# A change to a kernel

A Trainium2 kernel in raw Bass. Each change is traced through the code before it is run; then its result is given, and at the end why.

## The kernel

This version passes the check below. Parts that the changes do not touch are left out, as marked.

~~~python
import concourse.bass as bass
from concourse import mybir
from contextlib import ExitStack
def decoder_layer(nc, x_tok, x_T, ctx_tok, ctx_T, W_dtw_T, W_dt_T, b_dt, A_log, W_BC_T, Dp, ln_g, ln_b, W_out_T,
                  gate_kernel, gate_bias, outnorm, router_w, w1, w3, w2, out):
    f32, bf16, i32 = mybir.dt.float32, mybir.dt.bfloat16, mybir.dt.int32
    ALU, ACT, AX = mybir.AluOpType, mybir.ActivationFunctionType, mybir.AxisListType
    ds = bass.ds
    P = 128
    D, T = x_T.shape
    S = 64
    N = A_log.shape[1]
    R = W_dtw_T.shape[1]
    CH = 512
    NCH = T // CH
# ... lines 16 to 18 left out
    BIG = 1.0e30
    NR, RS = 22, 13
    ctx = ExitStack()
    with ctx:
        def sb(name, shape, dt=f32):
            return ctx.enter_context(nc.sbuf_tensor(name, shape, dt))
        def pb(name, shape):
            return ctx.enter_context(nc.psum_tensor(name, shape, f32))
        def sem(name):
            return ctx.enter_context(nc.semaphore(name))
        wdtw = sb("wdtw", [D, R])
        wdt = sb("wdt", [R, D])
        bdt = sb("bdt", [D, 1])
        alog = sb("alog", [D, N])
        Aneg = sb("Aneg", [D, N])
        wbc = sb("wbc", [D, 2 * N])
        dp = sb("dp", [D, 1])
        lng = sb("lng", [D, 1])
        lnb = sb("lnb", [D, 1])
        wout = sb("wout", [D, D])
# ... lines 39 to 41 left out
        ident = sb("ident", [P, P])
        center = sb("center", [P, P])
# ... lines 44 to 46 left out
        proj = sb("proj", [D, 2 * D])
        cvec = sb("cvec", [P, D])
        sel = sb("sel", [96, 2 * N, P], bf16)
        eps5 = sb("eps5", [P, 1])
        PAD = CH
        xT = sb("xT", [D, T])
# ... lines 53 to 61 stand in the diff
        h = sb("h", [D, DEPTH, CH])
        c_sb = sb("c_sb", [D, DEPTH, CH])
        hc = sb("hc", [D, DEPTH, CH])
        y_sb = sb("y_sb", [D, CH])
        p_sb = sb("p_sb", [P, TB, D])
        xbuf = sb("xbuf", [P, TB, D])
# ... lines 68 to 77 left out
        x1_st = sb("x1_st", [P, TB, D])
        x1T_st = sb("x1T_st", [D, CH])
        cT_st = sb("cT_st", [D, CH])
        x1_all = sb("x1_all", [P, NCH + 1, TB, D])
        x1T_all = sb("x1T_all", [D, T + PAD])
# ... lines 83 to 95 left out
        maskT = sb("maskT", [P, S])
        onorm = sb("onorm", [P, D])
        x2_st = y_sb[:].rearrange("p (b d) -> p b d", b=TB)
        x1c = sb("x1c", [P, TB, D])
        x1Tc = sb("x1Tc", [D, CH])
        cTc = sb("cTc", [D, CH])
        V1 = sb("V1", [P, TB * H, S // 2 + 1])
        lmask, Dm, Cm, mb = (v[:, 0:2].rearrange("p a c -> p (a c)") for v in (u, h, c_sb, hc))
        rs = sb("rs", [P, TB * H])
        rinv = sb("rinv", [P, TB * H])
        hsum = sb("hsum", [P, TB * H])
        vsum = sb("vsum", [P, TB * H])
        vlog = sb("vlog", [P, TB * H])
        vrs = sb("vrs", [P, TB * H])
# ... lines 110 to 118 stand in the diff
        REG = T + P
        NTIL = K2 * T // P + E
        NTAB = NTIL + 1
        SPARE = NTAB - K2 * T // P
        ROW = D + 2
# ... lines 124 to 126 left out
        w1_sb = decay[:, 0:E * F].rearrange("p (e f) -> p e f", e=E)
        w3_sb = dx[:, 0:E * F].rearrange("p (e f) -> p e f", e=E)
# ... lines 129 to 148 left out
        kstep = sb("kstep", [P, E, T // P])
        kcmp = sb("kcmp", [P, E, T // P])
# ... lines 151 to 159 left out
        tge, tw = (v[:].rearrange("p a c -> p (a c)")[:, 0:NTAB * E].rearrange("p (n e) -> p n e", e=E) for v in (u, c_sb))
# ... lines 161 to 171 left out
        y0_all = decay[:, 0:T]
        y1_all = dx[:, 0:T]
        last_st, last_mv, last_lv, last_rs = (st, st2), (mv, mv2), (lv, lv2), (rstd, rstd2)
        last_nm = sb("last_nm", [P, 2, TB])
        x2_all = xT
        w1_flat = decay[:, 0:E * F]
        w3_flat = dx[:, 0:E * F]
        w2_flat = x1T_all[:, 0:E * F]
        xg_dram = nc.dram_tensor("xg_dram", (E * REG + SPARE * P, ROW), f32, kind="Internal").ap()
        y2_dram = nc.dram_tensor("y2_dram", (K2 * T + (E + SPARE) * P, D), f32, kind="Internal").ap()
        y_blocks = y2_dram[0:K2 * T].rearrange("(k c b p) d -> k p c b d", k=K2, p=P, b=TB)
        v4 = "p (b d) -> p b d"
        m_dram = nc.dram_tensor("m_dram", (NG, P), f32, kind="Internal").ap()
        pa = pb("pa", [P, 2, CH])
        pB = pb("pB", [P, 2, CH])
        pC = pb("pC", [P, 2, CH])
        py = pb("py", [P, CH])
        pq = pb("pq", [P, CH])
# ... lines 190 to 196 stand in the diff
        s_b1, s_b2, s_b3, s_b4 = sem("s_b1"), sem("s_b2"), sem("s_b3"), sem("s_b4")
        B_ready, C_ready, a_ready, C_copied = sem("B_ready"), sem("C_ready"), sem("a_ready"), sem("C_copied")
        u_done, h_done, hc_done, y_acc = sem("u_done"), sem("h_done"), sem("hc_done"), sem("y_acc")
        y_copied, p_done, p_copied, st_done = sem("y_copied"), sem("p_done"), sem("p_copied"), sem("st_done")
        mv_done, lv_done, rs_done, z_done = sem("mv_done"), sem("lv_done"), sem("rs_done"), sem("z_done")
# ... lines 202 to 204 left out
        x1T_done, x1T_copied, g_done, g_copied = sem("x1T_done"), sem("x1T_copied"), sem("g_done"), sem("g_copied")
        ld_chunk, ld_ctx, x1_kept, x1T_kept = sem("ld_chunk"), sem("ld_ctx"), sem("x1_kept"), sem("x1T_kept")
        s_reset = sem("s_reset")
        s_bc = sem("s_bc")
# ... lines 209 to 217 left out
        up_done, sil_done, mul_done, hT_tr, hT_cp, dn_done, y_cp, y_out = (
            sem("up_done"), sem("sil_done"), sem("mul_done"), sem("hT_tr"), sem("hT_cp"), sem("dn_done"), sem("y_cp"),
# ... lines 220 to 229 left out
                                                                     sem("vsum_done"), sem("vlog_done"), sem("vrs_done"))
        sc_done, zb_done, mvb_done, lvb_done, rsb_done, x2_done = (sem("sc_done"), sem("zb_done"), sem("mvb_done"),
                                                                   sem("lvb_done"), sem("rsb_done"), sem("x2_done"))
        x2T_done, x2T_copied, lg_done, lg_copied, x2_kept, x2T_kept = (sem("x2T_done"), sem("x2T_copied"),
                                                                       sem("lg_done"), sem("lg_copied"),
# ... lines 235 to 241 stand in the diff
        block = ctx.enter_context(nc.Block())
        @block.sync
        def _(sp):
# ... lines 245 to 260 stand in the diff
            sp.dma_start(rw[:], router_w).then_inc(ld_f, 16)
            def keep(c):
                sp.wait_ge(x1_done, c + 1)
                sp.dma_start(x1_all[:, ds(c, 1)].rearrange("p c b d -> p (c b) d"), x1_st[:]).then_inc(x1_kept, 16)
                sp.wait_ge(x1T_copied, c + 1)
                close_wait(sp)
                sp.dma_start(x1T_all[:, ds(c * CH, CH)], x1T_st[:]).then_inc(x1T_kept, 16)
            with sp.Fori(0, NCH) as c:
                sp.wait_ge(xc_done, c + 1)
                sp.dma_start(xbuf[:], x_blocks[:, ds(c, 1)].rearrange("p c b d -> p (c b) d")).then_inc(ld_chunk, 16)
                keep(c)
                sp.wait_ge(g_done, c + 1 + ONE)
                sp.dma_start(cT_st[:], ctx_T[:, ds(c * CH, CH)]).then_inc(ld_ctx, 16)
            keep(NCH)
            sp.wait_ge(x1_kept, 16 * (NCH + 1) + ONE)
            sp.wait_ge(x1T_kept, 16 * (NCH + 1) + ONE)
# ... lines 277 to 280 left out
            sp.wait_ge(a_ready, NCH * N + 2)
            sp.dma_start(w1_sb, w1.rearrange("e d f -> d e f")).then_inc(ld_f, 16)
            sp.wait_ge(u_done, NCH * N + 1)
# ... lines 284 to 286 left out
            def load_m(c, again=True):
                if again:
                    sp.wait_ge(lm1, c)
                    close_wait(sp)
                for j in range(2):
                    sp.dma_start(mb.rearrange("p (m s) -> p m s", s=S)[64 * j:64 * j + 64],
                                 m_v[j, ds(c, 1)].broadcast_to([64, TB * H, S])).then_inc(b_mb, 16)
            def load_T(c, again=True):
                if again:
                    sp.wait_ge(qk_done, c)
                    close_wait(sp)
                sp.dma_start(x1Tc[:], x1T_all[:, ds(c * CH + CH, CH)]).then_inc(b_x1T, 16)
                sp.dma_start(cTc[:], ctx_T[:, ds(c * CH, CH)]).then_inc(b_x1T, 16)
            def load_v(c, again=True):
                if again:
                    sp.wait_ge(av_done, c)
                    close_wait(sp)
                for b in range(TB):
                    sp.dma_start(V1[:, H * b:H * b + H, 0:S // 2],
                                 c_blocks[:, ds(c, 1), b].rearrange("p c (h e) -> p (c h) e", h=H)).then_inc(b_v, 16)
            def load_x1(c, again=True):
                if again:
                    sp.wait_ge(zb_done, c)
                    close_wait(sp)
                sp.dma_start(x1c[:], x1_all[:, ds(c + 1, 1)].rearrange("p c b d -> p (c b) d")).then_inc(b_x1, 16)
            def keep_x2(c):
                sp.wait_ge(x2_done, c + 1)
                close_wait(sp)
# ... lines 315 to 345 left out
            def load_x(q, slot):
                i = 4 * q + slot
                row = sp.value_load(rowt[0:1, ds(i, 1)], min_val=0, max_val=E * REG + (SPARE - 1) * P)
                sp.wait_ge(xT_tr, i - 3 + 4)
                close_wait(sp)
                sp.dma_start(xin[:, slot % 4], xg_dram[ds(row, P), 0:D]).then_inc(x_in[slot % 4], 16)
            def load_meta(q, slot):
                i = 4 * q + slot
                row = sp.value_load(rowt[0:1, ds(i, 1)], min_val=0, max_val=E * REG + (SPARE - 1) * P)
                sp.wait_ge(y_out[slot % 4], 16 * (q + slot // 4 + 1))
                close_wait(sp)
                sp.dma_start(meta[:, slot % 4], xg_dram[ds(row, P), D:ROW]).then_inc(m_in[slot % 4], 16)
            sp.wait_ge(tab_done, 2)
            load_x(0, 0)
            with sp.Fori(0, NTIL // 4) as it:
                for r in range(4):
                    i = it * 4 + r
                    load_x(it, r + 1)
                    load_meta(it, r)
# ... lines 365 to 367 left out
                sp.dma_start(y0_all[:, c * CH:(c + 1) * CH].rearrange(v4, b=TB), y_blocks[0][:, c]).then_inc(y_in[c], 16)
            for c in range(NCH):
                sp.wait_ge(fz, c + 1)
                sp.dma_start(out_blocks[:, c], y1_all[:, c * CH:(c + 1) * CH].rearrange(v4, b=TB)).then_inc(s_out, 16)
            sp.wait_ge(s_out, 16 * NCH)
# ... lines 373 to 396 stand in the diff
                pool.wait_ge(s_proj, 1)
                nc.gpsimd.tensor_tensor(xc[:], xbuf[:], cvec[:].unsqueeze(1).to_broadcast([P, TB, D]),
                                        ALU.add).then_inc(xc_done, 1)
            with pool.Fori(0, NCH) as c:
                for n in range(N):
                    k = c * N + n
                    if n == 1:
                        residual(c)
                    pool.wait_ge(h_done, k + 1 + 2)
                    pool.wait_ge(C_copied, k + 1)
                    pool.wait_ge(y_acc, k + 1)
                    nc.gpsimd.tensor_tensor(hc[:, n % DEPTH], h[:, n % DEPTH], c_sb[:, n % DEPTH],
                                            ALU.mult).then_inc(hc_done, 1)
            residual(NCH)
            pool.wait_ge(hc_done, NCH * N + DEPTH)
            pool.wait_ge(y_acc, NCH * N + 4)
# ... lines 413 to 415 left out
            nc.gpsimd.memset(V1[:, :, S // 2:], 1.0).then_inc(g_const, 1)
# ... lines 417 to 422 left out
            nc.gpsimd.memset(fence[:, 0:P:S], -BIG).then_inc(g_const, 1)
            imprecise = dict(allow_small_or_imprecise_dtypes=True)
            nc.gpsimd.iota(rank[:], pattern=[[-1, E]], base=E, channel_multiplier=0, **imprecise).then_inc(g_const, 1)
            nc.gpsimd.iota(regbase[:], pattern=[[REG, E]], base=0, channel_multiplier=0, **imprecise).then_inc(g_const, 1)
            nc.gpsimd.iota(carry[:], pattern=[[REG, E]], base=0, channel_multiplier=0, **imprecise).then_inc(g_const, 1)
            nc.gpsimd.iota(destf[:], pattern=[[T, K2], [P, TB]], base=0, channel_multiplier=1,
                           **imprecise).then_inc(g_const, 1)
            nc.gpsimd.iota(kstep[:], pattern=[[0, E], [P, T // P]], base=0, channel_multiplier=0,
                           **imprecise).then_inc(g_const, 1)
            nc.gpsimd.iota(tix[:], pattern=[[1, NTAB]], base=0, channel_multiplier=0, **imprecise).then_inc(g_const, 1)
            nc.gpsimd.iota(pcol[:], pattern=[[0, 1]], base=0, channel_multiplier=1, **imprecise).then_inc(g_const, 1)
            nc.gpsimd.iota(zrow[:, :, D].bitcast(i32), pattern=[[P, E + SPARE]], base=K2 * T,
                           channel_multiplier=1).then_inc(g_const, 1)
            nc.gpsimd.affine_select(out=tri_s[:], in_=tri_s[:], compare_op=ALU.is_gt, fill=0.0, base=0,
                                    pattern=[[1, P]], channel_multiplier=-1).then_inc(g_const, 1)
            nc.gpsimd.affine_select(out=tri[:], in_=tri[:], compare_op=ALU.is_ge, fill=0.0, base=0,
                                    pattern=[[1, P]], channel_multiplier=-1).then_inc(g_const, 1)
            pool.wait_ge(g_const, 20)
            nc.gpsimd.memset(tri[0:S, S:P], 0.0).then_inc(g_const, 1)
            pool.wait_ge(g_const, 21)
            for j in range(2):
                nc.gpsimd.affine_select(out=maskT[S * j:S * j + S], in_=maskT[S * j:S * j + S], compare_op=ALU.is_ge,
                                        fill=-BIG, base=0, pattern=[[1, S]],
                                        channel_multiplier=-1).then_inc(g_const, 1)
# ... lines 447 to 455 left out
            def start_mask(c):
                pool.wait_ge(b_mb, 32 * c + 32)
                pool.wait_ge(D_done, c + ONE)
                nc.gpsimd.tensor_tensor(lmask.rearrange("p (m s) -> p m s", s=S), maskT[:].unsqueeze(1).to_broadcast(v16),
                                        mb.rearrange("p (m s) -> p m s", s=S), ALU.subtract).then_inc(lm1, 1)
            def send_rows(c):
                pool.wait_ge(rows_done, c + 1 + ONE)
                pool.wait_ge(idx_done, c + 1)
                close_wait(pool)
# ... lines 465 to 472 left out
            with pool.Fori(0, NCH - 3) as c:
# ... lines 474 to 482 left out
            def scatter(q, slot):
# ... lines 484 to 486 left out
                close_wait(pool)
# ... lines 488 to 490 left out
            with pool.Fori(0, NTIL // 4) as it:
                for r in range(4):
                    scatter(it, r)
            for c in range(NCH):
                pool.wait_ge(y_in[c], 32)
                tok = slice(c * CH, (c + 1) * CH)
# ... lines 497 to 526 stand in the diff
            def project(c, half):
                pe.wait_ge(y_copied, c + 1)
                if half == 1:
                    pe.wait_ge(st_done, 2 * c + 1)
                    pe.wait_ge(p_copied, 2 * c + 1)
                else:
# ... lines 533 to 536 left out
                last.then_inc(p_done, 1)
            def transposes(c):
# ... lines 539 to 541 left out
                for b in range(TB):
                    last = nc.tensor.transpose(pq[:, b * P:(b + 1) * P], x1_st[:, b], ident[:])
                last.then_inc(x1T_done, 1)
            def gate_products(c):
                pe.wait_ge(x1T_copied, c + 1)
                pe.wait_ge(ld_ctx, 16 * (c + 1))
                for b in range(TB):
                    o = pq[:, b * 2 * H:(b + 1) * 2 * H]
                    nc.tensor.matmul(o, x1T_st[:, b * P:(b + 1) * P], gk[:, 0], start=True, stop=False)
                    last = nc.tensor.matmul(o, cT_st[:, b * P:(b + 1) * P], gkv[:], start=False, stop=True)
                last.then_inc(g_done, 1)
# ... lines 553 to 561 left out
            def sum_state(k, m):
                pe.wait_ge(hc_done, k - LAG + 1 + DEPTH)
                nc.tensor.matmul(py[:], ident[:], hc[:, m % DEPTH], start=False, stop=(m == N - 1)).then_inc(y_acc, 1)
            pe.wait_ge(hc_done, DEPTH)
            nc.tensor.matmul(py[:], ident[:], hc[:, DEPTH - 1], start=True, stop=False)
            with pe.Fori(0, NCH) as c:
                for n in range(N):
# ... lines 569 to 575 left out
                    if n == LAG:
                        pe.wait_ge(y_copied, c + 1)
                        close_wait(pe)
# ... lines 579 to 589 left out
            nc.tensor.transpose(pC[:, 0, 0:P], g_sb[:], ident[:]).then_inc(gate_step, 1)
            pe.wait_ge(gate_step, 5)
            nc.tensor.transpose(pC[:, 1, 0:P], mrow[:], ident[:]).then_inc(gate_step, 1)
            pe.wait_ge(E_ready, 1)
            HD = D // H
# ... lines 595 to 666 left out
            def up(q, slot):
# ... lines 668 to 671 left out
                close_wait(pe)
                lhs = xgT[:, slot % 4]
                nc.tensor.matmul(pa[:, slot % 2], lhs, w1_flat[:, ds(eo, F)], start=True, stop=True)
                nc.tensor.matmul(pB[:, slot % 2], lhs, w3_flat[:, ds(eo, F)], start=True, stop=True).then_inc(up_done, 1)
            def turn_h(q, slot):
                i = 4 * q + slot
                pe.wait_ge(mul_done, i + 1 + 2)
                pe.wait_ge(hT_cp, i + ONE)
# ... lines 680 to 682 left out
            def down(q, slot):
                i = 4 * q + slot
                eo = pe.value_load(eoff[0:1, ds(i, 1)], **tiles)
                pe.wait_ge(hT_cp, i + 1 + ONE)
                pe.wait_ge(y_cp, i - 1 + 2)
                close_wait(pe)
                o = (pC[:, 1] if slot % 2 else py[:])[:, 0:D]
                for f in range(FB):
                    last = nc.tensor.matmul(o, hT[:, slot % 2, f * P:(f + 1) * P], w2_flat[:, ds(eo + f * D, D)],
                                            start=(f == 0), stop=(f == FB - 1))
                last.then_inc(dn_done, 1)
            def turn_x(q, slot):
# ... lines 695 to 697 left out
                nc.tensor.transpose(pq[:, 0:P], xin[:, slot % 4], ident[:]).then_inc(xT_tr, 1)
            pe.wait_ge(x_in[0], 16)
            nc.tensor.transpose(pq[:, 0:P], xin[:, 0], ident[:]).then_inc(xT_tr, 1)
# ... lines 701 to 705 left out
            with pe.Fori(0, (NTIL - 4) // 4) as it:
                for r in range(4):
                    i = it * 4 + 1 + r
                    up(it, r + 2)
                    turn_x(it, r + 3)
                    turn_h(it, r + 1)
                    down(it, r)
# ... lines 713 to 715 left out
                if i + 2 < NTIL:
                    turn_x(0, i + 2)
                turn_h(0, i)
                down(0, i - 1)
            down(0, NTIL - 1)
# ... lines 721 to 747 stand in the diff
                copy_c(n)
            def tail(c, n):
                if n == 1:
                    act.wait_ge(y_acc, c * N + 4)
                    act.wait_ge(p_done, 2 * c + ONE)
                    nc.scalar.copy(y_sb[:], py[:]).then_inc(y_copied, 1)
                if n in (4, 6):
                    half = (n - 4) // 2
                    act.wait_ge(p_done, 2 * c + half + 1 + ONE)
                    act.wait_ge(z_done, c + ONE)
                    act.wait_ge(st_done, 2 * c + half + 1)
                    nc.scalar.copy(p_sb[:, 2 * half:2 * half + 2], pq[:].rearrange("p (b e) -> p b e", b=2)[:, :, 0:D]
                                   ).then_inc(p_copied, 1)
                if n == 7:
                    act.wait_ge(mv_done, c + 1 + ONE)
                    act.wait_ge(z_done, c + ONE)
                    nc.scalar.activation(lv[:], mv[:, :, 1], ACT.Ln, bias=eps5[:]).then_inc(lv_done, 1)
                    act.wait_ge(lv_done, c + 1)
                    nc.scalar.activation(rstd[:], lv[:], ACT.Exp, scale=-0.5).then_inc(rs_done, 1)
                if n == 10:
                    act.wait_ge(mv2_done, c + 1)
                    nc.scalar.activation(lv2[:], mv2[:, :, 1], ACT.Ln, bias=eps5[:]).then_inc(lv2_done, 1)
                    act.wait_ge(lv2_done, c + 1)
                    nc.scalar.activation(rstd2[:], lv2[:], ACT.Exp, scale=-0.5).then_inc(rs2_done, 1)
                if n == 13:
                    act.wait_ge(x1T_done, c + 1 + ONE)
                    act.wait_ge(x1T_kept, 16 * c + ONE)
                    nc.scalar.copy(x1T_st[:], pq[:]).then_inc(x1T_copied, 1)
            with act.Fori(0, NCH) as c:
                for n in range(N):
                    k = c * N + n
                    nxt = ds(c * CH, CH) if n < N - 2 else ds(c * CH + CH, CH)
                    act.wait_ge(h_done, k + 1 + 2)
                    decay_exp((n + 2) % N, nxt)
                    act.wait_ge(C_ready, k + 3)
                    act.wait_ge(hc_done, k + 3)
# ... lines 784 to 790 left out
            nc.scalar.activation(gabs[:].rearrange(v3, h=H), fg, ACT.Abs).then_inc(act_step, 1)
            act.wait_ge(act_step, 1)
            nc.scalar.activation(gexp[:], gabs[:], ACT.Exp, scale=-1.0).then_inc(act_step, 1)
            act.wait_ge(act_step, 2)
            nc.scalar.activation(glog[:], gexp[:], ACT.Ln, bias=1.0).then_inc(act_step, 1)
            act.wait_ge(gate_step, 7)
            nc.scalar.activation(floor_[:], nlog[:], ACT.Exp, scale=-1.0).then_inc(E_ready, 1)
            def attend_round(c, front=True, middle=True, back=True):
                if back:
                    act.wait_ge(x2T_done, c + ONE)
                    nc.scalar.copy(x2T_st[:], pq[:]).then_inc(x2T_copied, 1)
                if front:
                    act.wait_ge(lm2, c + 2 + ONE)
                    act.wait_ge(C_done, c + 1 + ONE)
                    nc.scalar.activation(Dm, lmask, ACT.Exp).then_inc(D_done, 1)
                if middle:
                    act.wait_ge(cen_done, c + 1)
                    nc.scalar.activation(sq[:], cen[:], ACT.Square).then_inc(sq_done, 1)
                    act.wait_ge(vsum_done, c + 1)
                    nc.scalar.activation(vlog[:], vsum[:], ACT.Ln, scale=float(H) / D, bias=eps5[:]).then_inc(vlog_done, 1)
                    act.wait_ge(vlog_done, c + 1)
                    nc.scalar.activation(vrs[:], vlog[:], ACT.Exp, scale=-0.5).then_inc(vrs_done, 1)
                if back:
                    act.wait_ge(r_step, NR * (c - 1) + RS)
                    nc.scalar.activation(share[:, 1], share[:, 0], ACT.Exp).then_inc(r_exp, 1)
                    act.wait_ge(sc_sem, 128 * (c - 1) + 16)
                    nc.scalar.copy(x2r[:, 0, :, 0:D], x2_st[:])
                    nc.scalar.copy(x2r[:, 1, :, 0:D], x2_st[:]).then_inc(rows_done, 1)
                if middle:
                    act.wait_ge(mvb_done, c + 1)
                    nc.scalar.activation(lv[:], mv[:, :, 1], ACT.Ln, bias=eps5[:]).then_inc(lvb_done, 1)
                    act.wait_ge(lvb_done, c + 1)
                    nc.scalar.activation(rstd[:], lv[:], ACT.Exp, scale=-0.5).then_inc(rsb_done, 1)
# ... lines 824 to 829 left out
            def gate_act(q, slot):
# ... lines 831 to 833 left out
                nc.scalar.activation(sil[:, slot % 2], pa[:, slot % 2], ACT.Silu).then_inc(sil_done, 1)
            def copy_hT(q, slot):
# ... lines 836 to 838 left out
                nc.scalar.copy(hT[:, slot % 2], pC[:, 0]).then_inc(hT_cp, 1)
            def weigh(q, slot):
# ... lines 841 to 845 left out
                nc.scalar.activation(yt[:, slot % 4], o, ACT.Copy, scale=meta[:, slot % 4, 1:2]).then_inc(y_cp, 1)
# ... lines 847 to 849 left out
            with act.Fori(0, (NTIL - 4) // 4) as it:
                for r in range(4):
                    i = it * 4 + 1 + r
                    gate_act(it, r + 2)
                    copy_hT(it, r + 1)
                    weigh(it, r)
# ... lines 856 to 866 left out
            def scale_rows(c):
                act.wait_ge(fnm, c + 1)
                act.wait_ge(res_done, c + 1)
                for b in range(TB):
                    rows = slice((c * TB + b) * D, (c * TB + b + 1) * D)
                    last = nc.scalar.activation(y1_all[:, rows], y0_all[:, rows], ACT.Identity,
                                                scale=last_rs[c % 2][:, b:b + 1], bias=last_nm[:, c % 2, b:b + 1])
                last.then_inc(fz, 1)
            for c in range(NCH):
# ... lines 876 to 878 left out
                nc.scalar.activation(last_lv[c % 2][:], last_mv[c % 2][:, :, 1], ACT.Ln, bias=eps5[:]).then_inc(flv, 1)
                act.wait_ge(flv, c + 1)
                nc.scalar.activation(last_rs[c % 2][:], last_lv[c % 2][:], ACT.Exp, scale=-0.5).then_inc(frs, 1)
                if c:
                    scale_rows(c - 1)
# ... lines 884 to 891 stand in the diff
            nc.vector.tensor_scalar(diag_dp[:], ident[:], dp[:], None, ALU.mult)
            nc.vector.tensor_copy(proj[:, D:2 * D], ident[:])
            nc.vector.tensor_tensor(gkv[:], gk[:, 1], gk[:, 2], ALU.add).then_inc(s_setup_pe, 1)
            dve.wait_ge(s_aexp, 1)
            nc.vector.tensor_scalar(Aneg[:], Aneg[:], -1.0, -1e-27, ALU.mult, ALU.min).then_inc(s_A, 2)
# ... lines 897 to 933 stand in the diff
                if n == 1:
                    dve.wait_ge(g_done, c + ONE)
                    nc.vector.tensor_tensor(gates[:, ds(c, 1)].rearrange("p c b g -> p (c b) g"),
                                            pq[:, 0:TB * 2 * H].rearrange("p (b g) -> p b g", b=TB),
                                            gbias[:].unsqueeze(1).to_broadcast([P, TB, 2 * H]),
                                            ALU.add).then_inc(g_copied, 1)
                if n in (4, 6):
                    half = (n - 4) // 2
                    dve.wait_ge(p_done, 2 * c + half + 1 + ONE)
                    dve.wait_ge(mv_done, c + ONE)
# ... lines 944 to 946 left out
                if n == 7:
                    dve.wait_ge(st_done, 2 * c + 2)
                    close_wait(dve)
                    for b in range(TB):
                        last = nc.vector.bn_aggr(mv[:, b], st[:, b])
                    last.then_inc(mv_done, 1)
                if n == 8:
# ... lines 954 to 956 left out
                    for b in range(TB):
                        last = nc.vector.scalar_tensor_tensor(z[:, b], p_sb[:, b], rstd[:, b:b + 1], xc[:, b],
                                                              ALU.mult, ALU.add)
                    last.then_inc(z_done, 1)
                if n == 9:
                    dve.wait_ge(z_done, c + 1 + ONE)
# ... lines 963 to 965 left out
                if n == 10:
                    dve.wait_ge(st2_done, c + 1)
                    close_wait(dve)
# ... lines 969 to 971 left out
                if n == 11:
                    dve.wait_ge(rs2_done, c + 1)
                    dve.wait_ge(x1_kept, 16 * c + ONE)
                    dve.wait_ge(x1T_done, c + ONE)
# ... lines 976 to 979 left out
            with dve.Fori(0, NCH) as c:
                for n in range(N):
# ... lines 982 to 984 left out
                    dve.wait_ge(h_done, k + 1)
# ... lines 986 to 988 left out
                    dve.wait_ge(hc_done, k + 1)
                    nc.vector.tensor_tensor_scan(h[:, n % DEPTH], pa[:, n % 2], u[:, n % DEPTH], 0.0, ALU.mult,
                                                 ALU.add).then_inc(h_done, 1)
# ... lines 992 to 999 left out
            nc.vector.scalar_tensor_tensor(lfg[:].rearrange(v3, h=H), gv[:, :, H:2 * H], 0.0, glog[:].rearrange(v3, h=H),
                                           ALU.min, ALU.subtract).then_inc(gate_step, 1)
            dve.wait_ge(gate_step, 2)
            nc.vector.tensor_copy(cs_sb[:], pq[:, 0:NG])
            nc.vector.tensor_tensor(g_sb[:].rearrange(v3, h=H), gv[:, :, 0:H], pq[:, 0:NG].rearrange(v3, h=H),
                                    ALU.subtract).then_inc(gate_step, 1)
            dve.wait_ge(gate_step, 4)
            nc.vector.tensor_tensor_scan(mrow[:], fence[:], pC[:, 0, 0:P], 0.0, ALU.add, ALU.max).then_inc(gate_step, 1)
# ... lines 1008 to 1010 left out
            nc.vector.tensor_tensor(nlog[:], cs_sb[:], pC[:, 1, 0:NG], ALU.add).then_inc(gate_step, 1)
            dve.wait_ge(E_ready, 1)
            HD = D // H
# ... lines 1014 to 1024 left out
            def weights(c):
                dve.wait_ge(D_done, c + 1 + ONE)
                dve.wait_ge(qk_done, c + 1)
                scale = float(HD) ** -0.5
# ... lines 1029 to 1103 left out
            def route(c, part):
# ... lines 1105 to 1108 left out
                if 1 <= part <= 10:
                    k, what = (part - 1) // 5, (part - 1) % 5
                    src = rest[:] if k else lgc[:]
# ... lines 1112 to 1273 left out
            def add_rows(c):
                tok = slice(c * CH, (c + 1) * CH)
# ... lines 1276 to 1346 left out
~~~

## The check

Each version is built for the chip and then run in the instruction-level simulator with its race detector on. The run must end, and the outputs must be finite and agree with the reference within bounds. A version can fail by a data race, a semaphore race, a deadlock, NaN or inf, wrong values, a read of memory that it has not written, or a refusal by the build. The simulator fills memory that was never written with NaN and refuses most reads of bytes that still belong to an earlier tile.

## Change 1, to the kernel above

~~~diff
--- before.py
+++ after.py
@@ -53,9 +53,7 @@
         dx = sb("dx", [D, T + PAD])
         decay = sb("decay", [D, T + PAD])
         bcs = sb("bcs", [96, T + PAD], bf16)
-        dt_sb = sb("dt_sb", [R, CH])
-        bc32 = sb("bc32", [2 * N, CH])
-        res1 = sb("res1", [2 * N, CH])
+        b3t = sb("b3t", [2 * N, 2, CH], bf16)
         DEPTH = 4
         LAG = 2
         u = sb("u", [D, DEPTH, CH])
@@ -110,9 +108,11 @@
         hv = sb("hv", [P, TB * H, S // 2])
         cen = sb("cen", [P, TB * H, S // 2])
         sq = sb("sq", [P, TB * H, S // 2])
-        flat3 = lambda v: v[:].rearrange("p a b -> p (a b)")
-        pabs, pexp, plog, prel = flat3(hv), flat3(cen), flat3(sq), flat3(x1c)
-        delta = x1Tc[:]
+        flat = lambda v: v[:].rearrange("p a b -> p (a b)") if len(v.shape) == 3 else v[:]
+        pabs, pexp, plog, prel = (hv, x1Tc), (cen, cTc), (sq, x1T_st), (x1c, x1_st)
+        pabs, pexp, plog, prel = ([flat(v) for v in pair] for pair in (pabs, pexp, plog, prel))
+        dt_sb = h[0:R, 0:2]
+        res1 = c_sb[0:2 * N, 0:2]
         E, F = w1.shape[0], w1.shape[2]
         FB = F // P
         K2 = 2
@@ -190,7 +190,8 @@
         ld_w, ld_x, ld_g = sem("ld_w"), sem("ld_x"), sem("ld_g")
         s_memset, s_const, s_const2 = sem("s_memset"), sem("s_const"), sem("s_const2")
         s_setup_pe, s_proj, s_aexp = sem("s_setup_pe"), sem("s_proj"), sem("s_aexp")
-        s_A = sem("s_A")
+        s_A, s_ident = sem("s_A"), sem("s_ident")
+        LW = 7
         s_dtp, s_dts, s_pre, s_bcp = sem("s_dtp"), sem("s_dts"), sem("s_pre"), sem("s_bcp")
         s_abs, s_ex, s_log, s_rel, s_dl, s_dx, s_dec = (sem("s_abs"), sem("s_ex"), sem("s_log"), sem("s_rel"),
                                                         sem("s_dl"), sem("s_dx"), sem("s_dec"))
@@ -235,7 +236,7 @@
                                                                        sem("x2_kept"), sem("x2T_kept"))
         ld_f = sem("ld_f")
         ONE = 1
-        primed = (hT_cp, s_dts, s_b2, s_abs, s_rel, s_pre, s_dl, z_done, g_done, p_done, x1T_kept, x1_kept, x1T_done, mv_done,
+        primed = (hT_cp, z_done, g_done, p_done, x1T_kept, x1_kept, x1T_done, mv_done,
                   lm2, C_done, hv_done, lg_copied, x2_kept, r_exp, D_done, x2T_done, rows_done)
         def close_wait(engine):
             engine.sem_inc(passed, 1)
@@ -245,16 +246,18 @@
             for started in primed:
                 sp.sem_inc(started, ONE)
             sp.sem_inc(mul_done, 2)
-            sp.sem_inc(h_done, 2)
+            for two_back in (h_done, s_dts, s_b2, s_abs, s_rel, s_pre, s_b4):
+                sp.sem_inc(two_back, 2)
             sp.sem_inc(dn_done, 1)
             sp.sem_inc(y_cp, 2)
             sp.sem_inc(xT_tr, 4)
-            for dst, src in ((wdtw[:], W_dtw_T), (wdt[:], W_dt_T), (bdt[:], b_dt), (alog[:], A_log),
-                             (wbc[:], W_BC_T), (dp[:], Dp), (lng[:], ln_g), (lnb[:], ln_b), (wout[:], W_out_T),
+            sp.dma_start(xT[:, 0:T // 2], x_T[:, 0:T // 2]).then_inc(ld_x, 16)
+            for dst, src in ((wdtw[:], W_dtw_T), (wbc[:], W_BC_T), (wdt[:], W_dt_T), (bdt[:], b_dt)):
+                sp.dma_start(dst, src).then_inc(ld_x, 16)
+            for dst, src in ((alog[:], A_log), (dp[:], Dp), (lng[:], ln_g), (lnb[:], ln_b), (wout[:], W_out_T),
                              (gk[:], gate_kernel.rearrange("(s p) g -> p s g", p=P)),
                              (gbias[:], gate_bias.broadcast_to([P, 2 * H]))):
                 sp.dma_start(dst, src).then_inc(ld_w, 16)
-            sp.dma_start(xT[:, :], x_T).then_inc(ld_x, 16)
             sp.dma_start(xbuf[:], x_blocks[:, 0]).then_inc(ld_chunk, 16)
             sp.dma_start(cT_st[:], ctx_T[:, 0:CH]).then_inc(ld_ctx, 16)
             sp.dma_start(onorm[:], outnorm.broadcast_to([P, D])).then_inc(ld_f, 16)
@@ -373,24 +376,43 @@
         @block.gpsimd
         def _(pool):
             nc.gpsimd.memset(ident[:], 0.0).then_inc(s_memset, 1)
+            nc.gpsimd.memset(eps5[:], 1e-5).then_inc(s_ident, 1)
+            pool.wait_ge(s_memset, 1)
+            nc.gpsimd.affine_select(out=ident[:], in_=ident[:], compare_op=ALU.not_equal, fill=1.0, base=0,
+                                    pattern=[[-1, P]], channel_multiplier=1).then_inc(s_ident, 1)
+            pool.wait_ge(s_ident, 2)
+            nc.gpsimd.tensor_scalar(center[:], ident[:], -1.0 / D, None, ALU.add).then_inc(s_ident, 1)
             nc.gpsimd.memset(sel[:], 0.0).then_inc(s_memset, 1)
-            nc.gpsimd.memset(eps5[:], 1e-5).then_inc(s_const, 1)
+            def spread_and_split(it, r):
+                c = 2 * it + r
+                tok = ds(c * CH, CH)
+                pool.wait_ge(s_dl, c + 1)
+                pool.wait_ge(s_b4, c + 2)
+                close_wait(pool)
+                nc.gpsimd.tensor_tensor(dx[:, tok], decay[:, tok], xT[:, tok], ALU.mult).then_inc(s_dx, 1)
+                pool.wait_ge(s_b3, c + 1)
+                pool.wait_ge(s_dx, c + 1)
+                close_wait(pool)
+                nc.gpsimd.tensor_tensor(bcs[64:96, tok], res1[:, r], b3t[:, r], ALU.subtract).then_inc(s_b4, 1)
+            pool.wait_ge(ld_x, 96)
+            with pool.Fori(0, NCH // 2) as it:
+                for r in range(2):
+                    spread_and_split(it, r)
+            pool.wait_ge(s_b4, NCH + 2)
             pool.wait_ge(s_memset, 2)
-            nc.gpsimd.affine_select(out=ident[:], in_=ident[:], compare_op=ALU.not_equal, fill=1.0, base=0,
-                                    pattern=[[-1, P]], channel_multiplier=1).then_inc(s_const, 1)
             for part in range(3):
-                pool.wait_ge(s_const, 2 + part)
+                if part:
+                    pool.wait_ge(s_const, part)
                 v = sel[2 * N * part:2 * N * (part + 1), :, :]
                 nc.gpsimd.affine_select(out=v, in_=v, compare_op=ALU.not_equal, fill=1.0, base=0,
                                         pattern=[[-1, 2 * N], [0, P]], channel_multiplier=1).then_inc(s_const, 1)
-            pool.wait_ge(s_const, 5)
+            pool.wait_ge(s_const, 3)
             nc.gpsimd.memset(dx[:, T:], 0.0).then_inc(s_const, 1)
             nc.gpsimd.memset(decay[:, T:], 0.0).then_inc(s_const, 1)
-            pool.wait_ge(s_const, 7)
+            nc.gpsimd.memset(hc[:, DEPTH - LAG:], 0.0).then_inc(hc_done, DEPTH)
+            pool.wait_ge(s_const, 5)
+            pool.wait_ge(hc_done, DEPTH)
             nc.gpsimd.memset(bcs[:, T:], 0.0).then_inc(s_const, 1)
-            pool.wait_ge(s_const, 8)
-            nc.gpsimd.tensor_scalar(center[:], ident[:], -1.0 / D, None, ALU.add).then_inc(s_const, 1)
-            nc.gpsimd.memset(hc[:, DEPTH - LAG:], 0.0).then_inc(hc_done, DEPTH)
             def residual(c):
                 pool.wait_ge(ld_chunk, 16 * (c + 1))
                 pool.wait_ge(z_done, c + ONE)
@@ -497,30 +519,41 @@
                 nc.gpsimd.tensor_tensor(x2_all[:, tok], x2_all[:, tok], y1_all[:, tok], ALU.add).then_inc(res_done, 1)
         @block.tensor
         def _(pe):
+            def rank_product(c, r):
+                pe.wait_ge(s_dts, c + 1)
+                close_wait(pe)
+                nc.tensor.matmul(pa[0:R, r], wdtw[:], xT[:, ds(c * CH, CH)], start=True, stop=True).then_inc(s_dtp, 1)
+            def bc_delta(c, r):
+                pe.wait_ge(s_b2, c + 1)
+                close_wait(pe)
+                nc.tensor.matmul(pC[0:2 * N, r], wbc[:], xT[:, ds(c * CH, CH)], start=True, stop=True).then_inc(s_bcp, 1)
+                pe.wait_ge(s_dts, c + 1 + 2)
+                pe.wait_ge(s_abs, c + 1)
+                pe.wait_ge(s_rel, c + 1)
+                nc.tensor.matmul(pB[:, r], wdt[:], dt_sb[:, r], start=True, stop=True).then_inc(s_pre, 1)
+            pe.wait_ge(ld_x, 96)
+            rank_product(0, 0)
+            with pe.Fori(0, NCH // 2 - 1) as it:
+                for r in range(2):
+                    rank_product(2 * it + r + 1, (r + 1) % 2)
+                    bc_delta(2 * it + r, r)
+            rank_product(NCH - 1, 1)
+            bc_delta(NCH - 2, 0)
+            bc_delta(NCH - 1, 1)
             pe.wait_ge(s_setup_pe, 1)
             nc.tensor.matmul(pq[:, 0:D], center[:], gw[:], start=True, stop=True)
             nc.tensor.matmul(pq[:, D:2 * D], lnb_rep[:], wout[:], start=True, stop=True).then_inc(s_const2, 1)
             pe.wait_ge(s_proj, 1)
-            pe.wait_ge(ld_x, 16)
-            with pe.Fori(0, NCH) as c:
-                x_c = xT[:, ds(c * CH, CH)]
-                pe.wait_ge(s_dts, c + ONE)
-                close_wait(pe)
-                nc.tensor.matmul(pa[0:R, 0], wdtw[:], x_c, start=True, stop=True).then_inc(s_dtp, 1)
-                pe.wait_ge(s_b2, c + ONE)
-                close_wait(pe)
-                nc.tensor.matmul(pa[0:2 * N, 1], wbc[:], x_c, start=True, stop=True).then_inc(s_bcp, 1)
-                pe.wait_ge(s_dts, c + 1 + ONE)
-                pe.wait_ge(s_abs, c + ONE)
-                pe.wait_ge(s_rel, c + ONE)
-                nc.tensor.matmul(pB[:, 0], wdt[:], dt_sb[:], start=True, stop=True).then_inc(s_pre, 1)
             def spread(k, n, tok):
                 nc.tensor.matmul(pB[:, n % 2], sel[:, n, :], bcs[:, tok], start=True, stop=True).then_inc(B_ready, 1)
             def spread_c(k, n, tok):
                 nc.tensor.matmul(pC[:, n % 2], sel[:, N + n, :], bcs[:, tok], start=True, stop=True).then_inc(C_ready, 1)
-            pe.wait_ge(s_b4, NCH)
-            pe.wait_ge(s_pre, NCH + ONE)
-            pe.wait_ge(s_rel, NCH + ONE)
+            pe.wait_ge(s_b4, NCH + 2)
+            pe.wait_ge(s_b2, NCH + 2)
+            pe.wait_ge(s_abs, NCH + 2)
+            pe.wait_ge(s_rel, NCH + 2)
+            pe.wait_ge(s_dec, 1)
+            pe.wait_ge(s_const, 6)
             for n in range(2):
                 spread(n, n, slice(0, CH))
                 spread_c(n, n, slice(0, CH))
@@ -721,27 +754,38 @@
         @block.scalar
         def _(act):
             nc.scalar.preload_act_table_set("natural_log_exp_and_others")
-            act.wait_ge(ld_w, 16 * 11)
+            act.dma_start(xT[:, T // 2:], x_T[:, T // 2:]).then_inc(ld_x, 16)
+            def copy_rank(c, r):
+                act.wait_ge(s_dtp, c + 1)
+                act.wait_ge(s_pre, c + 1)
+                nc.scalar.copy(dt_sb[:, r], pa[0:R, r]).then_inc(s_dts, 1)
+            def softplus(c, r):
+                act.wait_ge(s_pre, c + 1 + 2)
+                act.wait_ge(s_rel, c + 1 + 2)
+                nc.scalar.activation(pabs[r], pB[:, r], ACT.Abs, bias=bdt[:]).then_inc(s_abs, 1)
+                act.wait_ge(s_abs, c + 1 + 2)
+                nc.scalar.activation(pexp[r], pabs[r], ACT.Exp, scale=-1.0).then_inc(s_ex, 1)
+                act.wait_ge(s_ex, c + 1)
+                nc.scalar.activation(plog[r], pexp[r], ACT.Ln, bias=1.0).then_inc(s_log, 1)
+            copy_rank(0, 0)
+            with act.Fori(0, NCH // 2 - 1) as it:
+                for r in range(2):
+                    copy_rank(2 * it + r + 1, (r + 1) % 2)
+                    softplus(2 * it + r, r)
+            copy_rank(NCH - 1, 1)
+            softplus(NCH - 2, 0)
+            softplus(NCH - 1, 1)
+            act.wait_ge(ld_w, 16 * LW)
             nc.scalar.activation(Aneg[:], alog[:], ACT.Exp).then_inc(s_aexp, 1)
-            with act.Fori(0, NCH) as c:
-                act.wait_ge(s_dtp, c + 1)
-                act.wait_ge(s_pre, c + ONE)
-                nc.scalar.copy(dt_sb[:], pa[0:R, 0]).then_inc(s_dts, 1)
-                act.wait_ge(s_rel, c + 1 + ONE)
-                nc.scalar.activation(pabs, pB[:, 0], ACT.Abs, bias=bdt[:]).then_inc(s_abs, 1)
-                act.wait_ge(s_abs, c + 1 + ONE)
-                nc.scalar.activation(pexp, pabs, ACT.Exp, scale=-1.0).then_inc(s_ex, 1)
-                act.wait_ge(s_ex, c + 1)
-                act.wait_ge(s_dl, c + ONE)
-                nc.scalar.activation(plog, pexp, ACT.Ln, bias=1.0).then_inc(s_log, 1)
             def decay_exp(n, tok):
                 close_wait(act)
                 nc.scalar.activation(pa[:, n % 2], decay[:, tok], ACT.Exp, scale=Aneg[:, n:n + 1]).then_inc(a_ready, 1)
             def copy_c(n):
                 nc.scalar.copy(c_sb[:, n % DEPTH], pC[:, n % 2]).then_inc(C_copied, 1)
-            act.wait_ge(s_dec, NCH)
+            act.wait_ge(s_dec, 1)
             act.wait_ge(s_A, 2)
-            act.wait_ge(s_b2, NCH + ONE)
+            act.wait_ge(s_b4, NCH + 2)
+            act.wait_ge(s_const, 6)
             for n in range(2):
                 decay_exp(n, slice(0, CH))
                 act.wait_ge(C_ready, n + 1)
@@ -884,8 +928,32 @@
             scale_rows(NCH - 1)
         @block.vector
         def _(dve):
-            dve.wait_ge(ld_w, 16 * 11)
-            dve.wait_ge(s_const, 9)
+            def split(c, r):
+                tok = ds(c * CH, CH)
+                dve.wait_ge(s_bcp, c + 1)
+                close_wait(dve)
+                nc.vector.tensor_copy(bcs[0:32, tok], pC[0:2 * N, r]).then_inc(s_b1, 1)
+                dve.wait_ge(s_pre, c + 1 + 2)
+                nc.vector.tensor_scalar(prel[r], pB[:, r], bdt[:], 0.0, ALU.add, ALU.max).then_inc(s_rel, 1)
+                dve.wait_ge(s_b1, c + 1)
+                dve.wait_ge(s_b4, c + 1)
+                close_wait(dve)
+                nc.vector.tensor_tensor(res1[:, r], pC[0:2 * N, r], bcs[0:32, tok], ALU.subtract).then_inc(s_b2, 1)
+                dve.wait_ge(s_b2, c + 1 + 2)
+                nc.vector.tensor_copy(b3t[:, r], res1[:, r]).then_inc(s_b3, 1)
+                dve.wait_ge(s_rel, c + 1 + 2)
+                dve.wait_ge(s_log, c + 1)
+                close_wait(dve)
+                nc.vector.tensor_tensor(decay[:, tok], prel[r], plog[r], ALU.add).then_inc(s_dl, 1)
+                dve.wait_ge(s_b3, c + 1)
+                close_wait(dve)
+                nc.vector.tensor_copy(bcs[32:64, tok], b3t[:, r]).then_inc(s_bc, 1)
+            dve.wait_ge(ld_x, 96)
+            with dve.Fori(0, NCH // 2) as it:
+                for r in range(2):
+                    split(2 * it + r, r)
+            dve.wait_ge(ld_w, 16 * LW)
+            dve.wait_ge(s_ident, 3)
             dve.sem_inc(y_acc, 2)
             nc.vector.tensor_scalar(gw[:], wout[:], lng[:], None, ALU.mult)
             nc.vector.tensor_copy(lnb_rep[:], lnb[:].to_broadcast([D, P]))
@@ -897,37 +965,13 @@
             dve.wait_ge(s_const2, 1)
             nc.vector.tensor_copy(proj[:, 0:D], pq[:, 0:D])
             nc.vector.tensor_copy(cvec[:], pq[:, D:2 * D]).then_inc(s_proj, 1)
-            dve.wait_ge(ld_x, 16)
-            with dve.Fori(0, NCH) as c:
-                tok = ds(c * CH, CH)
-                dve.wait_ge(s_bcp, c + 1)
-                close_wait(dve)
-                nc.vector.tensor_copy(bcs[0:32, tok], pa[0:2 * N, 1]).then_inc(s_b1, 1)
-                dve.wait_ge(s_pre, c + 1 + ONE)
-                nc.vector.tensor_scalar(prel, pB[:, 0], bdt[:], 0.0, ALU.add, ALU.max).then_inc(s_rel, 1)
-                dve.wait_ge(s_b1, c + 1)
-                nc.vector.tensor_tensor(res1[:], pa[0:2 * N, 1], bcs[0:32, tok], ALU.subtract).then_inc(s_b2, 1)
-                dve.wait_ge(s_rel, c + 1 + ONE)
-                dve.wait_ge(s_log, c + 1)
-                nc.vector.tensor_tensor(delta, prel, plog, ALU.add).then_inc(s_dl, 1)
-                dve.wait_ge(s_b2, c + 1 + ONE)
-                close_wait(dve)
-                nc.vector.tensor_copy(bcs[32:64, tok], res1[:]).then_inc(s_b3, 1)
-                dve.wait_ge(s_dl, c + 1 + ONE)
-                nc.vector.tensor_tensor(dx[:, tok], delta, xT[:, tok], ALU.mult).then_inc(s_dx, 1)
-                dve.wait_ge(s_b3, c + 1)
-                close_wait(dve)
-                nc.vector.tensor_copy(bc32[:], bcs[32:64, tok]).then_inc(s_bc, 1)
-                dve.wait_ge(s_dx, c + 1)
-                nc.vector.memset(delta.rearrange("p (b s) -> p b s", s=S)[:, :, 0:1], BIG).then_inc(s_reset, 1)
-                dve.wait_ge(s_reset, c + 1)
-                close_wait(dve)
-                nc.vector.tensor_copy(decay[:, tok], delta).then_inc(s_dec, 1)
-                dve.wait_ge(s_bc, c + 1)
-                nc.vector.tensor_tensor(bcs[64:96, tok], res1[:], bc32[:], ALU.subtract).then_inc(s_b4, 1)
+            dve.wait_ge(s_dx, NCH)
+            dve.wait_ge(s_dl, NCH)
+            dve.wait_ge(s_bc, NCH)
+            nc.vector.memset(decay[:, 0:T:S], BIG).then_inc(s_dec, 1)
             def product(n, tok):
                 nc.vector.tensor_tensor(u[:, n % DEPTH], dx[:, tok], pB[:, n % 2], ALU.mult).then_inc(u_done, 1)
-            dve.wait_ge(s_dx, NCH)
+            dve.wait_ge(s_const, 6)
             dve.wait_ge(B_ready, 1)
             product(0, slice(0, CH))
             def tail(c, n):
~~~

### Trace

1. Hunks in order.
- Buffers: `dt_sb`, `bc32`, `res1` (2 KiB each) go; `b3t` [2N, 2, CH] bf16 (2 KiB) comes.
- Scratch: `pabs/pexp/plog/prel` become pairs over `hv,x1Tc`, `cen,cTc`, `sq,x1T_st`, `x1c,x1_st`; `dt_sb` is a view of `h`, `res1` of `c_sb`.
- Semaphores: `s_ident` added; `LW = 7`; `s_dl` loses its priming; `s_dts, s_b2, s_abs, s_rel, s_pre, s_b4` are primed by 2.
- sp: half of `xT` and four weights go on `ld_x`, seven loads on `ld_w`.
- pool: `ident`/`center` come first, then the `dx` product and the third bf16 part, then `sel` and the pads.
- pe, act, dve: the setup loop is two-slotted, over `pa`, `pB`, `pC` banks 0 and 1. dve ends with one strided `memset` of `decay`.

2. Load counts. `ld_x`: first half of `xT`, then `wdtw, wbc, wdt, bdt`, is 5 on sp; act adds 1. That is 6 × 16 = 96, the number waited for by pe, dve and pool, so no partial count is used. `ld_w`: `alog, dp, lng, lnb, wout, gk, gbias` is 7, equal to `LW`. act reads `bdt` after `s_pre`, which pe raises after its own wait for 96. Both halves of `xT` meet at `T // 2`.

3. Does priming race with real increments? A wait for 1 or 2 must be met by sp alone. `s_dts`: `copy_rank(0)` needs `s_dtp` 1, and `rank_product(0)` needs `s_dts` 1, so sp went first. `s_pre`: its first real increment needs `s_dts` 3, hence `copy_rank(0)`, hence `s_pre` 1. `s_b2`: the first real one needs `s_bcp` 1, hence `s_b2` 1. `s_rel` and `s_abs` real ones follow `s_pre` 3, and pe passed `s_abs` 1 and `s_rel` 1 before that matmul. `s_b4`: pool itself waits for `c + 2` = 2 before its first. Every priming is ordered first.

4. `pa` and `dt_sb`. `rank_product(c)` waits `s_dts >= c+1`: c=0,1 pass on priming, c=2 needs 3, meaning `copy_rank(0)` has read bank 0. `copy_rank(c)` waits `s_pre >= c+1`: c=2 needs 3, so matmul 0 has read `dt_sb[:, 0]`. Delta matmul c waits `s_dts >= c+3`, so copy c is done. Each slot is reused only after its reader two chunks back.

5. `pB`. Matmul c waits `s_abs >= c+1` and `s_rel >= c+1`; at c=2 both readers of chunk 0 are done. Do act and dve read one bank together, which the Trainium skill's PSUM page calls a collision? dve goes at `s_pre >= c+3`; act's `Abs` also waits `s_rel >= c+3`, meaning dve's read of chunk c has ended. They are serial.

6. `pC`. The matmul waits `s_b2 >= c+1`; at c=2 the subtraction of chunk 0 has read bank 0, and the copy to `bcs[0:32]` was earlier, through `s_b1`. No act access exists in this phase.

7. Removed wait: act's `s_dl` before writing `plog`. Can `Ln` of chunk c overwrite `plog[r]` while dve still adds chunk c-2? act has waited `s_rel >= c+3`, an increment attached to a dve instruction that follows that add in the queue. The skill calls VectorE strict FIFO, apart from dependent reads overtaking a write's visibility. Here only the finish of an older read matters. The kept code signals `gw`, `lnb_rep` and `diag_dp` through the later `s_setup_pe`, the same chain for writes. The read is over when `Ln` starts.

8. dve's own reads after writes in `split`: `bcs[0:32]` has `s_b1 >= c+1`; `res1` has `s_b2 >= c+3`; `prel` has `s_rel >= c+3`; `b3t` has `s_b3 >= c+1`. On act, `pabs` has `s_abs >= c+3` and `pexp` has `s_ex >= c+1`. All waits name the immediate producer of the same chunk.

9. `res1` and `b3t` against pool. dve waits `s_b4 >= c+1` before writing `res1[:, r]`: c=2 needs 3, which is pool's chunk 0. `b3t` is written later still. pool reads after `s_b3 >= c+1`, whose instruction waited on `s_b2`. Covered in both directions.

10. The pool operands: `res1` (fp32) and `b3t` (bf16) both start at partition 0, the output `bcs[64:96]` at 64, all in SBUF. GpSimd may not touch PSUM and does not. Is an output on other partitions legal there? The Trainium skill does not say plainly; each core owns 16 partitions for ordinary compute. It remains a small doubt; starts are at quadrant boundaries. The value, `res1` minus its bf16 rounding, equals the former `res1 - bc32`.

11. Circular waits. act order is copy 0, copy 1, softplus 0; pe order is rank 0, rank 1, bc_delta 0. `copy_rank(1)` needs `s_pre` 2, primed. bc_delta 0 needs `s_dts` 3, given by copy 0. dve `split(0)` needs `s_bcp` 1, `s_pre` 3, `s_b4` 1, then `s_log` 1, which needs `s_rel` 3, raised earlier in the same split. In a middle trip, c=4: rank 5 needs `s_dts` 6, that is copies 0 to 3; act is then past copy 3. Last: the tails run rank NCH-1 in bank 1, then bc_delta NCH-2 and NCH-1, matching an even NCH. T is not printed; the code shows no odd count. No cycle.

12. pool constants. `s_ident` is 1 from `eps5`, 2 after `ident`, 3 after `center`; dve waits 3. `s_memset` reaches 2 before `sel` is selected. `s_const`: 3 selects, 2 pads, then `bcs` pad makes 6, the value waited for by pe, act and dve. `hc` is set with `hc_done` +4 before that.

13. `decay`. The new `memset(decay[:, 0:T:S], BIG)` comes after `s_dx` NCH (pool's reads of `decay`), `s_dl` NCH and `s_bc` NCH. Its columns are those of the old per-chunk memset, since CH is a multiple of 64. `dx` still uses the value before reset. `decay_exp` waits `s_dec` 1, and `Aneg` at most -1e-27 times 1e30 gives exp(-1000), 0.

14. Borrowed buffers after setup. `c_sb` is next written by `copy_c`, after act's `s_b4` NCH+2, covering pool's last `res1` read. `h` is next written by dve scans, after dve saw `s_pre` for all chunks. `x1T_st` is next written by act at n 13, after `s_dec`; `x1_st` by dve itself. `x1Tc` and `cTc` are loaded in the attention phase. pe writes `pB` and `pC` after `s_abs, s_rel, s_b2` NCH+2, and reads `bcs` after `s_b4` and `s_dec`. SBUF use shrinks.

15. Left-out lines might use `flat3`, `delta`, or an old `ld_w` total; nothing printed does. The semaphore total cannot be formed from the printed lines.

16. No fault emerges. The riskiest new access is act's write to `plog[r]` without `s_dl`, closed by `act.wait_ge(s_rel, c + 1 + 2)` with queue order; next is pool's partition-shifted output. The forecast is a pass.

Verdict before the run: it passes the check (chance of passing: 83 in 100).

### Result

The version passed the check.

## Why change 1 passed

A near version failed with a data race:

~~~text
RaceCondition: Serialization hazard (Pool instruction with Q7 core 0 writing SBUF partitions 64-79 then Pool instruction with Q7 core 4 writing SBUF partitions 64-79): the earlier instruction is Pool instruction #14 and engine Pool is only synchronized with Pool instructions through #13 when the current instruction issues; two Q7 cores both reading, or both writing, the same 16 SBUF partitions at the same time can corrupt data and hang the Pool engine (seen on trn2 hardware). Make the Pool engine wait for the earlier instruction's completion before it issues the current one.
Earlier instruction:
[cut]
~~~

From that version to this one:

~~~diff
--- before.py
+++ after.py
@@ -388,6 +388,5 @@
                 tok = ds(c * CH, CH)
                 pool.wait_ge(s_dl, c + 1)
-                if r == 1:
-                    pool.wait_ge(s_b4, c + 2)
+                pool.wait_ge(s_b4, c + 2)
                 close_wait(pool)
                 nc.gpsimd.tensor_tensor(dx[:, tok], decay[:, tok], xT[:, tok], ALU.mult).then_inc(s_dx, 1)
~~~

The weak place is the Pool queue in `spread_and_split`. The product writes all 128 partitions of `dx[:, tok]`; the subtraction writes `bcs[64:96, tok]`. Q7 cores are counted from the operand's start partition, so core 0 writes partitions 64-79 in the subtraction and core 4 writes them in the product. The rule comes from the message: two cores may not both write the same 16 partitions at once, and the cure it names is a wait on the earlier instruction's completion. The Trainium skill's GPSIMD page agrees that consecutive Pool instructions are no barrier between cores.

`pool.wait_ge(s_b4, c + 2)` supplies that wait. `s_b4` starts at 2, so chunk c starts its product only after c subtractions have completed: 3 at c=1, 4 at c=2.

The near version kept the wait only under `if r == 1`. At r=0 of a later trip, such as c=2, the product followed the subtraction of c=1 with only `s_dl` waited for, which through dve's own `s_b4` wait shows that the subtraction of c=0 is done, but not that of c=1. The message's order, core 0 then core 4, matches a subtraction followed by a product; #14 is likely that subtraction. Within a chunk, `pool.wait_ge(s_dx, c + 1)` covers the opposite order, and `pool.wait_ge(s_b4, NCH + 2)` covers the code after the loop.

The trace in hindsight. The forecast was right, but no step asked whether two Q7 cores could overlap on partitions 64-79. Step 3 quotes the deciding wait, "pool itself waits for `c + 2` = 2 before its first", only for priming order. Step 10 came nearest: it noted the output at 64 but asked only whether that is legal, and did not follow it to the product before it. Step 16 ranked the `plog[r]` access first; the near version's run puts the Pool pair forward instead.

The recounts hold: `ld_x` 96, `ld_w` 7 loads, `s_const` 6, `s_b4` 3 at c=2 for `res1`. The result settles the build and simulator side of step 10's doubt; its chip side stays open. Step 11 assumed an even NCH, and step 15 rested on left-out lines.

To carry over. When work moves to Pool with operands that start at different partitions, map each operand's cores from its own start, and check that every adjacent pair, across the loop's back edge too, has a wait on the earlier instruction's completion.
